# A change to a kernel

A Trainium2 kernel in raw Bass. Each change is traced through the code before it is run; then its result is given, and at the end why.

## The inputs

The reference program's inputs, by name, type and shape:

~~~text
x: float32 [1250, 1024]
src: int32 [20000]
dst: int32 [20000]
L0_gnn_W: float32 [4, 1024, 256]
L0_gnn_a_l: float32 [4, 256]
L0_gnn_a_r: float32 [4, 256]
L0_ffn_rail_maker: float32 [4, 64, 16, 16]
L0_ffn_rail_up_proj: float32 [4, 64, 64, 16]
L0_ffn_w_cproj: float32 [1024, 16384]
L1_gnn_W: float32 [1024, 1024]
L1_gnn_b: float32 [1024]
L1_ffn_w1s: float32 [1024, 256]
L1_ffn_w2s: float32 [1024, 256]
L1_ffn_w3s: float32 [256, 1024]
L1_ffn_W1: float32 [8, 1024, 256]
L1_ffn_W2: float32 [8, 1024, 256]
L1_ffn_W3: float32 [8, 256, 1024]
L1_ffn_Wg: float32 [1024, 8]
~~~

## The kernel

This version passes the check below. Parts that the changes do not touch are left out, as marked.

~~~python
from contextlib import ExitStack
import concourse.bass as bass
from concourse import mybir
F32 = mybir.dt.float32
F32R = mybir.dt.float32r
F16 = mybir.dt.float16
I32 = mybir.dt.int32
U16 = mybir.dt.uint16
ALU = mybir.AluOpType
ACT = mybir.ActivationFunctionType
AX = mybir.AxisListType
NODES = 1250
# ... lines 13 to 15 left out
P = 125
TILES = NODES // P
# ... lines 18 to 22 left out
BANK = 512
# ... lines 24 to 26 left out
PAIRS = RAILS // 2
EXPERTS = 8
INTER = 256
SLOT = 128
SLOTS = (NODES - EXPERTS) // SLOT + EXPERTS
# ... lines 32 to 69 left out
def opening(nc, ident, room, counts, ct, cnt, deg, indeg, X_all, x, w, a_l, a_r, z_d, el, er, src, dst, maker, up, combs, scales, spare, eps):
# ... lines 71 to 73 left out
    with ExitStack() as ctx:
# ... lines 75 to 87 left out
        begin, before = c.sb("begin", [TILES, 1], F32), c.sb("before", [TILES, TILES], F32)
# ... lines 89 to 116 left out
        ps_t = c.ps("ps_t", [128, 3, BANK])
# ... lines 118 to 130 left out
        x_turned, xt_set, z_sum, z_set = c.sem("x_turned"), c.sem("xt_set"), c.sem("z_sum"), c.sem("z_set")
# ... lines 132 to 139 left out
        with nc.Block() as block:
            @block.sync
            def _(sp):
# ... lines 143 to 147 left out
                sp.dma_start(up_c, up.rearrange("(o r) j h k -> (r j) o (h k)", r=8)).then_inc(weights_in, 16)
# ... lines 149 to 168 left out
            def _(pool):
                nc.gpsimd.memset(ident[:], 0.0).then_inc(ident_zero, 1)
                pool.wait_ge(ident_zero, 1)
                nc.gpsimd.affine_select(out=ident[:], in_=ident[:], compare_op=ALU.not_equal, fill=1.0, base=0,
# ... lines 173 to 196 left out
            def _(dve):
# ... lines 198 to 275 left out
                def comb_scales():
# ... lines 277 to 284 left out
                    nc.vector.tensor_scalar(scales["gelu"][:], two[:].bitcast(F32), 2.0 ** -COMB_UP / XN_UP, None, ALU.mult)
# ... lines 286 to 343 left out
            def _(pe):
                def turn(t):
                    pe.wait_ge(xn_set, t + 1)
                    if t >= 1:
                        pe.wait_ge(tu_ready, t)
                    for k in range(KT):
                        mm = nc.tensor.transpose(ps_t[:, k // 4, (k % 4) * 128:(k % 4) * 128 + P], xn[:, k * 128:(k + 1) * 128],
                                                 ident[0:P, 0:P])
                    mm.then_inc(x_turned, 1)
                def combine():
                    pe.wait_ge(spread_set, 2)
                    for o in range(OCTETS):
                        if o >= 3:
                            pe.wait_ge(comb_set, o - 2)
                        for h in range(HEADS):
                            mm = nc.tensor.matmul(ps_t[:, o % 3, h * 128:(h + 1) * 128],
# ... lines 360 to 374 left out
                nc.tensor.transpose(ps_z[0:2 * GROUPS, 0, 0:P], ends[:], ident[0:P, 0:P]).then_inc(ends_turned, 1)
                pe.wait_ge(ends_set, 1)
                nc.tensor.transpose(ps_z[0:TILES, 1, 0:2 * GROUPS], ends_col[:, 0:1].broadcast_to((2 * GROUPS, TILES)),
                                    ident[0:2 * GROUPS, 0:2 * GROUPS]).then_inc(ends_out, 1)
# ... lines 379 to 382 left out
                for t in range(TILES):
# ... lines 384 to 398 left out
                    if t == 0:
                        combine()
                        pe.wait_ge(comb_set, OCTETS)
                        turn(0)
                    pe.wait_ge(xt_set, t + 1)
                    half_z(t, 0)
                    pe.wait_ge(f_ready, t + 1)
                    for j in range(TILES):
                        mm = nc.tensor.transpose(ps_t[0:P, j // 4, (j % 4) * P:(j % 4 + 1) * P],
                                                 count_f[:, j * P:(j + 1) * P], ident[0:P, 0:P])
                    mm.then_inc(turned, 1)
                    half_z(t, 1)
                    if t + 1 < TILES:
                        turn(t + 1)
            @block.scalar
            def _(act):
# ... lines 415 to 417 left out
                def x_copy(t):
# ... lines 419 to 421 left out
                    for h in range(2):
                        cp = nc.scalar.copy(xt[t % 2][:, 4 * h:4 * h + 4, :],
                                            ps_t[:, h, :].rearrange("p (k f) -> p k f", f=128)[:, :, 0:P])
                    cp.then_inc(xt_set, 1)
                def z_copy(t, half):
# ... lines 427 to 430 left out
                    nc.scalar.copy(z[:, half * BANK:(half + 1) * BANK], ps_z[:, half, :]).then_inc(z_set, 1)
# ... lines 432 to 443 left out
                for t in range(TILES):
# ... lines 445 to 449 left out
                    if t == 0:
                        for o in range(OCTETS):
                            act.wait_ge(comb_sum, o + 1)
                            nc.scalar.copy(comb[:, o, :], ps_t[:, o % 3, :]).then_inc(comb_set, 1)
# ... lines 454 to 462 left out
                    for a, b in ((0, 4), (4, 8), (8, TILES)):
                        cp = nc.scalar.copy(ct[:, a:b, t * P:(t + 1) * P], ps_t[0:P, a // 4, 0:(b - a) * P]
# ... lines 465 to 473 left out
def attention(nc, X, ident, ct, cnt, z_d, el, er, deg, dis, stat_parts, spare, mean_var, std, rstd, eps):
# ... lines 475 to 480 left out
    with ExitStack() as ctx:
# ... lines 482 to 493 left out
        with ExitStack() as inner:
# ... lines 495 to 498 left out
            with nc.Block() as block:
# ... lines 500 to 532 left out
                def _(act):
                    def take_rows(n, row, h):
                        act.wait_ge(rows_turned, n + 1)
                        for a, w in ((0, 4), (4, 4), (8, TILES - 8)):
                            cp = nc.scalar.copy(row[:, h, a * P:(a + w) * P], ps_row[n % 2][0:P, a // 4, 0:w * P])
# ... lines 538 to 554 left out
                def _(pe):
                    def spread(n, col, h):
                        if n >= 2:
                            pe.wait_ge(rows_set, n - 1)
                        for t in range(TILES):
                            mm = nc.tensor.transpose(ps_row[n % 2][:, t // 4, (t % 4) * P:(t % 4 + 1) * P],
                                                     col[:, t, h:h + 1].broadcast_to((P, 128)), ident[0:P, 0:P])
# ... lines 562 to 577 left out
        def bank(g, d):
            return (g * HALF_T + d) % BANKS
        with nc.Block() as block:
            @block.vector
            def _(dve):
# ... lines 583 to 596 left out
                def take(g):
                    h, half = g // 2, g % 2
                    dve.wait_ge(used, (g + 1) * TILES)
                    a = bank(g, 0)
# ... lines 601 to 611 left out
                    for d in range(HALF_T):
                        b = bank(g, d)
# ... lines 614 to 667 left out
            def _(pe):
                pe.wait_ge(ones_set, 1)
                for m, (h, half, s) in enumerate(body):
# ... lines 671 to 674 left out
                    for d in range(HALF_T):
# ... lines 676 to 678 left out
                        mm = nc.tensor.matmul(ps_o[:, bank(g, d), 0:ZW], wt[m % DEEP][:, d * P:(d + 1) * P],
                                              zh[:, h, s, :], start=(s == 0), stop=(s == TILES - 1))
                    mm.then_inc(used, 1)
def rails(nc, X, mean_var, rstd, ident, combs, scales, cproj, stat_parts, w_land, row, next_scales, w_next, bias, std, eps, rooms, xt_d):
# ... lines 683 to 687 left out
    UNITS = PAIRS // 2
# ... lines 689 to 696 left out
    PARTS = ((0, 0, 2), (2, 4, 5), (0, 2, 4))
    TOP = {"b12": 0, "b11": 1, "b22": 2, "b21": 3}
    END = UNITS - 1
# ... lines 700 to 703 left out
    A_TURN = (0, 1, 0, 1, 2, 3, 2, 3)
    W_TURN = (0, 1, 2, 3, 2, 3, 4, 5)
    with ExitStack() as ctx:
# ... lines 707 to 770 left out
        with nc.Block() as block:
            @block.sync
            def _(sp):
# ... lines 774 to 817 left out
                def body(u, left):
# ... lines 819 to 832 left out
                    if left == 1:
                        sp.wait_ge(xs_in[0], 128 * UNITS - 64)
                        sp.wait_ge(xs_in[1], 128 * UNITS)
# ... lines 836 to 873 left out
            def _(act):
                def x_hi(t):
# ... lines 876 to 878 left out
                    nc.scalar.copy(by_four(stage[t % STAGES]["hi"]), turned(t)).then_inc(xt_hi_set, 1)
# ... lines 880 to 888 left out
                def gelu(name, j, before, room, junk_of):
                    bank, lo, hi = PARTS[j]
                    act.wait_ge(h_sum, before + j + 1)
                    if j == 0 and room is not None:
                        act.wait_ge(a_lo_set, room)
                    if j == 0 and junk_of is not None:
                        act.wait_ge(summed, junk_of)
                    if hi - lo == 2:
                        source = ps[:, 5 + bank:7 + bank, 0:2 * W].rearrange("p a (h f) -> p a h f", h=2)
                        to = raw[name][:, :, lo * P:hi * P].rearrange("p (a h) f -> p a h f", a=2)
                    else:
                        source = ps[:, 5 + bank, 0:HEADS * P].rearrange("p (h f) -> p h f", h=HEADS)
                        to = raw[name][:, :, lo * P:hi * P]
                    nc.scalar.activation(to, source, ACT.Gelu, scale=scales["gelu"][:, 0:1]).then_inc(gelu_set[name], 1)
# ... lines 903 to 926 left out
                def end_a_hi(p):
                    n, turn = 7 * END + p, 7 * END + A_TURN[p]
# ... lines 929 to 959 left out
                gelu("a11", 0, 0, None, None)
                gelu("a11", 1, 0, None, None)
                x_hi(TILES - 1)
                a_hi(0, 0, 0, 0)
                gelu("a11", 2, 0, None, None)
                a_hi(0, 0, 0, 1)
                w_hi(0, 1, 0)
                for j in range(3):
                    gelu("a21", j, 3, None, None)
                def body(u, b, left):
                    for q in range(7):
                        if q < 6:
                            a_hi(u, q + 1, b, 0)
                            a_hi(u, q + 1, b, 1)
                            if isinstance(u, int) and u == 0 and q == 0:
                                for j in range(3):
                                    gelu("a22", j, 6, None, None)
# ... lines 977 to 987 left out
                        if q == 1:
                            for j in range(3):
                                gelu("a12", j, 12 * u + 9, 14 * u + 2, 4 * u + 4)
                        if q == 2:
                            w_sum("b12", u + 1, "a21", 14 * u + 8)
                        if q == 4:
                            for j in range(3):
                                gelu("a21", j, 12 * u + 12, 14 * u + 8, 4 * u + 5)
                            w_sum("b11", u + 1, "a22", 14 * u + 12)
                        if q == 5:
                            for j in range(3):
                                gelu("a11", j, 12 * u + 15, 14 * u + 14, None)
                            w_sum("b22", u + 1, "a22", 14 * u + 12)
                        if q == 6:
                            for j in range(3):
                                gelu("a22", j, 12 * u + 18, 14 * u + 12, 4 * u + 7)
# ... lines 1004 to 1008 left out
                for j in range(3):
                    gelu("a12", j, 12 * END + 9, 14 * END + 2, 4 * END + 4)
# ... lines 1011 to 1019 left out
            def _(dve):
# ... lines 1021 to 1061 left out
                def end_a_lo(p):
                    part, turn = hid[(p + 1) % 2], 7 * END + A_TURN[p]
                    for piece in range(2):
                        dve.wait_ge(a_hi_set, 2 * turn + piece + 1)
# ... lines 1066 to 1293 left out
            def _(pe):
                pe.sem_inc(acc_sum, 10)
                def turn(t):
                    pe.wait_ge(xn_set, t + 1)
                    if t == 4:
                        pe.wait_ge(xt_lo_set, 1)
                    if t >= HALF_T:
                        pe.wait_ge(xt_lo_set, max(HALF_T, t - 1))
                    for k in range(KT):
                        mm = nc.tensor.transpose(ps[:, turn_bank(t) + k // 4, (k % 4) * P:(k % 4 + 1) * P],
                                                 xn[t % 2][:, k * 128:(k + 1) * 128], ident[0:P, 0:P])
                    mm.then_inc(xt_turned, 1)
                def hidden(name, j, before, turns):
                    pair, half = BLOCK[name]
                    bank, lo, hi = PARTS[j]
# ... lines 1309 to 1313 left out
                    for h in range(HEADS):
                        at = 5 + bank + (h // 2 if hi - lo == 2 else 0)
# ... lines 1316 to 1347 left out
                for t in range(TILES - 1):
                    turn(t)
# ... lines 1350 to 1352 left out
                turn(TILES - 1)
# ... lines 1354 to 1396 left out
def graph_layer(nc, X, mean_var, rstd, ident, w_part, row, scales, counts, dis, indeg, combs, stat_parts, std, eps, own_w1g, own_w2, Wg, w1s, w2s):
# ... lines 1398 to 1400 left out
    with ExitStack() as ctx:
# ... lines 1402 to 1440 left out
        with nc.Block() as block:
            @block.sync
            def _(sp):
# ... lines 1444 to 1448 left out
                sp.dma_start(own_w1g[:, :, INTER:INTER + EXPERTS], Wg.rearrange("(k p) f -> p k f", p=128)).then_inc(shared_in, 16)
                sp.dma_start(own_w1g[:, :, 0:INTER], w1s.rearrange("(k p) f -> p k f", p=128)).then_inc(shared_in, 16)
# ... lines 1451 to 1470 left out
            def _(act):
                def x_hi(t):
# ... lines 1473 to 1475 left out
                    for a in range(2):
                        cp_ = nc.scalar.copy(xt[t % 2]["hi"][:, 4 * a:4 * a + 4, :], ps_x[a][:, :, 0:P])
                    cp_.then_inc(xt_hi_set, 1)
                def count_hi(j):
# ... lines 1480 to 1482 left out
                    nc.scalar.copy(cp[j % RING][:], cnt[j % RING][:]).then_inc(c_hi_set, 1)
                def big_high():
                    act.wait_ge(big_set, 1)
                    nc.scalar.copy(big_hi[:], big[:]).then_inc(big_hi_set, 1)
                def pick_copy(half):
                    act.wait_ge(picked, half + 1)
                    nc.scalar.copy(h_pick[:, half, :], ps_x[half][0:PICKS].rearrange("p a f -> p (a f)")).then_inc(h_pick_set, 1)
# ... lines 1490 to 1515 left out
            def _(dve):
# ... lines 1517 to 1574 left out
                nc.vector.tensor_copy(own[:], ident[0:P, 0:P]).then_inc(own_set, 1)
# ... lines 1576 to 1631 left out
            def _(pe):
                def turn(t):
                    pe.wait_ge(xn_set, t + 1)
                    if t >= 1:
                        pe.wait_ge(xt_lo_set, t)
                    for k in range(KT):
                        mm = nc.tensor.transpose(ps_x[k // 4][:, k % 4, 0:P], xn[t % 2][:, k * 128:(k + 1) * 128],
                                                 ident[0:P, 0:P])
                    mm.then_inc(turned, 1)
                turn(0)
                for t in range(TILES):
                    pe.wait_ge(xt_lo_set, t + 1)
                    if t + 1 < TILES:
                        turn(t + 1)
# ... lines 1646 to 1686 left out
                    pe.wait_ge(h_pick_set, half + 1)
                    nc.tensor.matmul(ps_z[(TILES + j) % 3][:, half * BANK:(half + 1) * BANK], big_lo[:, j * P:(j + 1) * P],
                                     h_pick[:, half, :], start=False, stop=True).then_inc(summed, 1)
                for j in range(TILES):
                    pe.wait_ge(c_hi_set, j + 1)
                    aggregate(j, 0)
                    if j == 0:
                        pick_out(0)
                        aggregate(0, 1)
                        pick_out(1)
                        pe.wait_ge(big_lo_set, 1)
                        add_low(0, 0)
                        continue
                    if j == 1:
                        add_low(0, 1)
                    add_low(j, 0)
                    aggregate(j, 1)
                    add_low(j, 1)
def experts(nc, X, mean_var, rstd, ident, own_w1g, own_w2, w3s, W1, W2, W3, xn_d, out):
    TE = [P, TILES, EXPERTS]
    RING = 3
    XN = 3
    with ExitStack() as ctx:
        c = Core(nc, ctx, "ffn")
        logits = c.sb("logits", TE, F32)
        tokens, slot_expert = c.sb("tokens", [SLOT, SLOTS], I32), c.sb("slot_expert", [1, SLOTS], I32)
        xn = [c.sb(f"xn{k}", [P, DIM], F32) for k in range(XN)]
        xt = [c.sb(f"xt{k}", [128, KT, SLOT], F32) for k in range(2)]
        own_w3 = c.sb("own_w3", [128, 2, DIM], F32)
        w12 = [c.sb(f"w12_{k}", [128, KT, 2 * INTER], F32) for k in range(RING)]
        w3 = [c.sb(f"w3_{k}", [128, 2, DIM], F32) for k in range(RING)]
        gelu_f = [c.sb(f"gelu{k}", [SLOT, INTER], F32) for k in range(2)]
        gate_f = [c.sb(f"gate{k}", [SLOT, INTER], F32) for k in range(2)]
        own_gt = c.sb("own_gt", [128, TILES, 2, P], F32)
        gt = [c.sb(f"gt{k}", [128, 2, SLOT], F32) for k in range(2)]
        xg = [c.sb(f"xg{k}", [SLOT, DIM], F32) for k in range(2)]
        res = [c.sb(f"res{k}", [SLOT, DIM], F32) for k in range(2)]
        best, best_key = c.sb("best", [P, TILES], F32), c.sb("best_key", [P, TILES], F32)
        rank_i, rank = c.sb("rank_i", TE, I32), c.sb("rank", TE, F32)
        is_best, key, hot = c.sb("is_best", TE, F32), c.sb("key", TE, F32), c.sb("hot", TE, F32)
        upper, ones = c.sb("upper", [P, P], F32), c.sb("ones", [P, P], F32)
        cum = c.sb("cum", [P, TILES + 1, EXPERTS], F32)
        level_i, level = c.sb("level_i", [P, EXPERTS, TILES], I32), c.sb("level", [P, EXPERTS, TILES], F32)
        above = c.sb("above", [P, EXPERTS, TILES], F32)
        slots, upto, base = [c.sb(n, [P, EXPERTS], F32) for n in ("slots", "upto", "base")]
        order_i, order = c.sb("order_i", [P, EXPERTS, EXPERTS], I32), c.sb("order", [P, EXPERTS, EXPERTS], F32)
        counted = c.sb("counted", [P, EXPERTS, EXPERTS], F32)
        place1, place2, place3 = c.sb("place1", TE, F32), c.sb("place2", TE, F32), c.sb("place3", TE, F32)
        pos, pos_i = c.sb("pos", [P, TILES], F32), c.sb("pos_i", [P, TILES], I32)
        slot_i, slot = c.sb("slot_i", [1, SLOTS, EXPERTS], I32), c.sb("slot", [1, SLOTS, EXPERTS], F32)
        past = c.sb("past", [1, SLOTS, EXPERTS], F32)
        of_slot = c.sb("of_slot", [1, SLOTS], F32)
        node_i, node1 = c.sb("node_i", [P, TILES], I32), c.sb("node1", [P, TILES], F32)
        lane_i, lane = c.sb("lane_i", [P, SLOT], I32), c.sb("lane", [P, SLOT], F32)
        first_i, first = c.sb("first_i", [P, SLOTS], I32), c.sb("first", [P, SLOTS], F32)
        low_i, high_i = c.sb("low_i", [P, TILES], I32), c.sb("high_i", [P, TILES], I32)
        low, high = c.sb("low", [P, TILES], F32), c.sb("high", [P, TILES], F32)
        in_lane, in_slot = c.sb("in_lane", [P, TILES, SLOT], F32), c.sb("in_slot", [P, TILES, SLOTS], F32)
        put = c.sb("put", [P, TILES, SLOTS], F32)
        nobody, token_f = c.sb("nobody", [SLOT, SLOTS], F32), c.sb("token_f", [SLOT, SLOTS], F32)
# ... lines 1747 to 1752 stand in the diff
        xn_set, xn_stored = c.sem("xn_set"), [c.sem(f"xn_stored{k}") for k in range(XN)]
        turned, xt_set, up_sum = c.sem("turned"), c.sem("xt_set"), c.sem("up_sum")
        gelu_set, logits_set, gate_set = c.sem("gelu_set"), c.sem("logits_set"), c.sem("gate_set")
        g_turned, gt_set, y_sum, y_taken = c.sem("g_turned"), c.sem("gt_set"), c.sem("y_sum"), c.sem("y_taken")
        xs_stored = [c.sem(f"xs_stored{k}") for k in range(TILES)]
        blank, xg_in = c.sem("blank"), [c.sem(f"xg_in{k}") for k in range(2)]
        out_stored = [c.sem(f"out_stored{k}") for k in range(2)]
        made, upper_set, step, hot_set, ranked = [c.sem(n) for n in ("made", "upper_set", "step", "hot_set", "ranked")]
        put_set, slot_set = c.sem("put_set"), c.sem("slot_set")
        placed, tokens_set = c.sem("placed"), c.sem("tokens_set")
        UNITS = TILES + SLOTS
        with nc.Block() as block:
            @block.sync
            def _(sp):
                sp.dma_start(own_w3[:], w3s.rearrange("(k p) f -> p k f", p=128)).then_inc(own_in, 16)
                for t in range(TILES):
                    sp.wait_ge(xn_set, t + 1)
                    rows_to(sp, xn_d[t * P:(t + 1) * P, :], xn[t % XN][:], xn_stored[t % XN])
                sp.wait_ge(slot_set, 1)
                sources = [w.rearrange("e (k p) f -> e p k f", p=128) for w in (W1, W2, W3)]
                def load(s):
                    r = s % RING
                    which = sp.value_load(slot_expert[0:1, s:s + 1], min_val=0, max_val=EXPERTS - 1)
                    if s >= RING:
                        sp.wait_ge(up_sum, TILES + s - RING + 1)
                    sp.dma_start(w12[r][:, :, 0:INTER], sources[0][which]).then_inc(up_in[r], 16)
                    sp.dma_start(w12[r][:, :, INTER:2 * INTER], sources[1][which]).then_inc(up_in[r], 16)
                    if s >= RING:
                        sp.wait_ge(y_sum, 2 * (TILES + s - RING) + 2)
                    sp.dma_start(w3[r][:], sources[2][which]).then_inc(down_in[r], 16)
                for s in range(SLOTS):
                    load(s)
            @block.gpsimd
            def _(pool):
                nc.gpsimd.iota(rank_i[:], [[0, TILES], [-1, EXPERTS]], base=EXPERTS, channel_multiplier=0).then_inc(made, 1)
                nc.gpsimd.iota(level_i[:], [[0, EXPERTS], [SLOT, TILES]], base=0, channel_multiplier=0).then_inc(made, 1)
                nc.gpsimd.iota(order_i[:], [[-1, EXPERTS], [1, EXPERTS]], base=0, channel_multiplier=0).then_inc(made, 1)
                nc.gpsimd.iota(slot_i[:], [[1, SLOTS], [0, EXPERTS]], base=0, channel_multiplier=0).then_inc(made, 1)
                nc.gpsimd.iota(node_i[:], [[P, TILES]], base=1, channel_multiplier=1).then_inc(made, 1)
                nc.gpsimd.iota(lane_i[:], [[1, SLOT]], base=0, channel_multiplier=0).then_inc(made, 1)
                nc.gpsimd.iota(first_i[:], [[SLOT, SLOTS]], base=0, channel_multiplier=0).then_inc(made, 1)
                nc.gpsimd.memset(ones[:], 1.0).then_inc(made, 1)
                pool.wait_ge(made, 8)
                nc.gpsimd.affine_select(out=upper[:], in_=ones[:], compare_op=ALU.is_gt, fill=0.0, base=0,
                                        pattern=[[1, P]], channel_multiplier=-1).then_inc(upper_set, 1)
                for b in range(2):
                    nc.gpsimd.memset(xg[b][:], 0.0).then_inc(blank, 1)
                pool.wait_ge(blank, 2)
                for k in range(XN):
                    pool.wait_ge(xn_stored[k], 32 * ((TILES - 1 - k) // XN + 1))
                pool.wait_ge(tokens_set, 1)
                def gather(s):
                    if s >= 2:
                        pool.wait_ge(turned, 2 * (TILES + s - 2) + 2)
                    nc.gpsimd.indirect_dma_start(out=xg[s % 2][:], out_offset=None, in_=xn_d,
                                                 in_offset=bass.IndirectOffsetOnAxis(ap=tokens[:, s:s + 1], axis=0),
                                                 bounds_check=NODES - 1, oob_is_err=False).then_inc(xg_in[s % 2], 16)
                def scatter(s):
                    pool.wait_ge(y_taken, 2 * (TILES + s) + 2)
                    nc.gpsimd.indirect_dma_start(out=out, out_offset=bass.IndirectOffsetOnAxis(ap=tokens[:, s:s + 1], axis=0),
                                                 in_=res[s % 2][:], in_offset=None, bounds_check=NODES - 1,
                                                 oob_is_err=False, compute_op=ALU.add).then_inc(out_stored[s % 2], 16)
                gather(0)
                gather(1)
                for t in range(TILES):
                    pool.wait_ge(xs_stored[t], 32)
                gather(2)
                for s in range(SLOTS):
                    if s + 3 < SLOTS:
                        gather(s + 3)
                    scatter(s)
                for b in range(2):
                    pool.wait_ge(out_stored[b], 16 * ((SLOTS - 1 - b) // 2 + 1))
            @block.scalar
            def _(act):
                def x_copy(u):
                    n = P if u < TILES else SLOT
                    for h in range(2):
                        act.wait_ge(turned, 2 * u + h + 1)
                        if u >= 2:
                            act.wait_ge(up_sum, u - 1)
                        nc.scalar.copy(xt[u % 2][:, 4 * h:4 * h + 4, 0:n], ps_t[h][:, :, 0:n]).then_inc(xt_set, 1)
                def gelu(u):
                    n = P if u < TILES else SLOT
                    act.wait_ge(up_sum, u + 1)
                    if u >= 2:
                        act.wait_ge(gate_set, u - 1)
                    nc.scalar.activation(gelu_f[u % 2][0:n, :], ps_a[u % 2][0:n, 0:INTER], ACT.Gelu).then_inc(gelu_set, 1)
# ... lines 1841 to 1859 stand in the diff
                for t in range(TILES):
                    store(t)
                x_copy(TILES)
                gelu(TILES)
                x_copy(TILES + 1)
                for u in range(TILES, UNITS):
                    g_copy(u)
                    if u + 1 < UNITS:
                        gelu(u + 1)
                    if u + 2 < UNITS:
                        x_copy(u + 2)
            @block.vector
            def _(dve):
                n = [0]
                def chain(ins):
                    n[0] += 1
                    ins.then_inc(step, 1)
                    dve.wait_ge(step, n[0])
                def bc(a, shape, axis):
                    return a.unsqueeze(axis).broadcast_to(shape)
                def normalise(t):
                    if t >= XN:
                        dve.wait_ge(turned, 2 * (t - XN) + 2)
                        dve.wait_ge(xn_stored[t % XN], 32 * (t // XN))
                    nc.vector.tensor_scalar(xn[t % XN][:], X[:, t, :], mean_var[:, t, 0:1], rstd[:, t:t + 1],
                                            ALU.subtract, ALU.mult).then_inc(xn_set, 1)
                def gate(u):
                    m = P if u < TILES else SLOT
                    dve.wait_ge(gelu_set, u + 1)
                    if u < TILES:
                        nc.vector.tensor_copy(logits[:, u, :], ps_a[u % 2][0:P, INTER:INTER + EXPERTS]).then_inc(logits_set, 1)
                    if u >= 2:
                        dve.wait_ge(g_turned, u - 1)
                    nc.vector.tensor_tensor(gate_f[u % 2][0:m, :], gelu_f[u % 2][0:m, :], ps_b[u % 2][0:m, 0:INTER],
                                            ALU.mult).then_inc(gate_set, 1)
                def own_out(t):
                    for h in range(2):
                        cols = slice(h * BANK, (h + 1) * BANK)
                        dve.wait_ge(y_sum, 2 * t + h + 1)
                        nc.vector.tensor_tensor(X[:, t, cols], ps_y[0:P, h, :], X[:, t, cols], ALU.add).then_inc(y_taken, 1)
                def slot_out(s):
                    u = TILES + s
                    if s >= 2:
                        dve.wait_ge(out_stored[s % 2], 16 * ((s - 2) // 2 + 1))
                    for h in range(2):
                        cols = slice(h * BANK, (h + 1) * BANK)
                        dve.wait_ge(y_sum, 2 * u + h + 1)
                        nc.vector.tensor_copy(res[s % 2][:, cols], ps_y[:, h, :]).then_inc(y_taken, 1)
                normalise(0)
                normalise(1)
                normalise(2)
                dve.wait_ge(made, 8)
                for a, b in ((rank, rank_i), (level, level_i), (order, order_i), (node1, node_i), (lane, lane_i), (first, first_i)):
                    nc.vector.tensor_copy(a[:], b[:])
                nc.vector.tensor_copy(slot[:], slot_i[:])
                chain(nc.vector.memset(cum[:, 0, :], 0.0))
                for u in range(TILES):
                    gate(u)
                    if u + 3 < TILES:
                        normalise(u + 3)
                dve.wait_ge(logits_set, TILES)
                chain(nc.vector.tensor_reduce(best[:], logits[:], AX.X, ALU.max))
                chain(nc.vector.tensor_tensor(is_best[:], logits[:], bc(best[:], TE, 2), ALU.is_equal))
                chain(nc.vector.tensor_tensor(key[:], is_best[:], rank[:], ALU.mult))
                chain(nc.vector.tensor_reduce(best_key[:], key[:], AX.X, ALU.max))
                nc.vector.tensor_tensor(hot[:], key[:], bc(best_key[:], TE, 2), ALU.is_equal).then_inc(hot_set, 1)
                own_out(0)
                dve.wait_ge(ranked, 1)
                all_of = ps_b[0][0:P, 0:TILES * EXPERTS].rearrange("p (t e) -> p t e", e=EXPERTS)
                rank_of = ps_a[0][0:P, 0:TILES * EXPERTS].rearrange("p (t e) -> p t e", e=EXPERTS)
                for t in range(TILES):
                    chain(nc.vector.tensor_tensor(cum[:, t + 1, :], cum[:, t, :], all_of[:, t, :], ALU.add))
                chain(nc.vector.tensor_tensor(above[:], level[:], bc(cum[:, TILES, :], [P, EXPERTS, TILES], 2), ALU.is_lt))
                chain(nc.vector.tensor_reduce(slots[:], above[:], AX.X, ALU.add))
                chain(nc.vector.scalar_tensor_tensor(counted[:], order[:], 0.0, bc(slots[:], [P, EXPERTS, EXPERTS], 1),
                                                     ALU.is_le, ALU.mult))
                chain(nc.vector.tensor_reduce(upto[:], counted[:], AX.X, ALU.add))
                chain(nc.vector.tensor_tensor(past[:], slot[:], bc(upto[0:1, :], [1, SLOTS, EXPERTS], 1), ALU.is_ge))
                chain(nc.vector.tensor_reduce(of_slot[:], past[:], AX.X, ALU.add))
                nc.vector.tensor_scalar(slot_expert[:], of_slot[:], float(EXPERTS - 1), None, ALU.min).then_inc(slot_set, 1)
                own_out(1)
                chain(nc.vector.tensor_tensor(base[:], upto[:], slots[:], ALU.subtract))
                chain(nc.vector.tensor_tensor(place1[:], cum[:, 0:TILES, :], rank_of, ALU.add))
                chain(nc.vector.scalar_tensor_tensor(place2[:], bc(base[:], TE, 1), float(SLOT), place1[:], ALU.mult, ALU.add))
                chain(nc.vector.tensor_tensor(place3[:], place2[:], hot[:], ALU.mult))
                chain(nc.vector.tensor_reduce(pos[:], place3[:], AX.X, ALU.add))
                chain(nc.vector.tensor_copy(pos_i[:], pos[:]))
                nc.vector.tensor_scalar(low_i[:], pos_i[:], SLOT - 1, None, ALU.bitwise_and)
                chain(nc.vector.tensor_scalar(high_i[:], pos_i[:], 4096 - SLOT, None, ALU.bitwise_and))
                nc.vector.tensor_copy(high[:], high_i[:])
                chain(nc.vector.tensor_copy(low[:], low_i[:]))
                chain(nc.vector.tensor_tensor(in_slot[:], bc(first[:], [P, TILES, SLOTS], 1), bc(high[:], [P, TILES, SLOTS], 2),
                                              ALU.is_equal))
                nc.vector.tensor_tensor(put[:], in_slot[:], bc(node1[:], [P, TILES, SLOTS], 2), ALU.mult)
                nc.vector.tensor_tensor(in_lane[:], bc(lane[:], [P, TILES, SLOT], 1), bc(low[:], [P, TILES, SLOT], 2),
                                        ALU.is_equal).then_inc(put_set, 1)
                own_out(2)
                dve.wait_ge(placed, 1)
                chain(nc.vector.tensor_scalar(nobody[:], ps_a[1][:, 0:SLOTS], 0.0, float(2 * NODES), ALU.is_equal, ALU.mult))
                chain(nc.vector.scalar_tensor_tensor(token_f[:], ps_a[1][:, 0:SLOTS], -1.0, nobody[:], ALU.add, ALU.add))
                nc.vector.tensor_copy(tokens[:], token_f[:]).then_inc(tokens_set, 1)
                for t in range(3, TILES):
                    own_out(t)
                gate(TILES)
                for s in range(SLOTS):
                    if s + 1 < SLOTS:
                        gate(TILES + s + 1)
# ... lines 1967 to 1973 stand in the diff
                    else:
# ... lines 1975 to 1982 stand in the diff
                        for k in range(4):
                            mm = nc.tensor.transpose(ps_t[h][:, k, 0:m], x[0:m, (4 * h + k) * 128:(4 * h + k + 1) * 128],
                                                     ident[0:m, 0:m])
                        mm.then_inc(turned, 1)
                def up(u):
# ... lines 1988 to 1993 stand in the diff
                    else:
                        m, s = SLOT, u - TILES
                        pe.wait_ge(up_in[s % RING], 32 * (s // RING + 1))
                        wa, wb = w12[s % RING][:, :, 0:INTER], w12[s % RING][:, :, INTER:2 * INTER]
                    na = INTER + EXPERTS if u < TILES else INTER
                    for k in range(KT):
                        pe.wait_ge(xt_set, 2 * u + k // 4 + 1)
                        nc.tensor.matmul(ps_a[b][0:m, 0:na], xt[b][:, k, 0:m], wa[:, k, :], start=(k == 0), stop=(k == KT - 1))
# ... lines 2002 to 2015 stand in the diff
                    pe.wait_ge(gt_set, u + 1)
                    if u < TILES:
                        g, w = own_gt[:, u], own_w3
                        if u == 0:
                            pe.wait_ge(own_in, 16)
                    else:
                        s = u - TILES
                        g, w = gt[u % 2], w3[s % RING]
                        pe.wait_ge(down_in[s % RING], 16 * (s // RING + 1))
                    for h in range(2):
                        if u >= 1:
                            pe.wait_ge(y_taken, 2 * (u - 1) + h + 1)
                        for k in range(2):
# ... lines 2029 to 2043 stand in the diff
                nc.tensor.matmul(ps_a[0][0:P, 0:TILES * EXPERTS], upper[:], flat, start=True, stop=True)
                nc.tensor.matmul(ps_b[0][0:P, 0:TILES * EXPERTS], ones[:], flat, start=True, stop=True).then_inc(ranked, 1)
                down(1)
                down(2)
                pe.wait_ge(put_set, 1)
                for t in range(TILES):
                    mm = nc.tensor.matmul(ps_a[1][:, 0:SLOTS], in_lane[:, t, :], put[:, t, :], start=(t == 0), stop=(t == TILES - 1))
# ... lines 2051 to 2065 stand in the diff
    def scratch(name, shape, dt=F32):
        return nc.dram_tensor(name, shape, dt, kind="Internal").ap()
    counts = scratch("counts", (NODES, NODES), U16)
    z_d = scratch("z_d", (NODES, DIM))
    xn_d = scratch("xn_d", (NODES, DIM))
    xt_d = scratch("xt_d", (2, 128, TILES, RAILS // 8 * P), F16)
    with ExitStack() as ctx:
        keep = Core(nc, ctx, "keep")
        X_all = keep.sb("X", [128, TILES, DIM], F32)
        X = X_all[0:P]
        ident = keep.sb("ident", [128, 128], F32)
        mean_var, rstd = keep.sb("mean_var", [P, TILES, 2], F32), keep.sb("rstd", [P, TILES], F32)
        el, er = keep.sb("el", [P, TILES, HEADS], F32), keep.sb("er", [P, TILES, HEADS], F32)
        dis = keep.sb("dis", [P, TILES], F32)
        stat_parts = keep.sb("stat_parts", [P, TILES, 2, 6], F32)
        scales = {n: keep.sb(f"scale_{n}", [128, 1], F32) for n in ("gelu", "hidden", "out")}
        deg, indeg = keep.sb("deg", [P, TILES], F32), keep.sb("indeg", [P, TILES], F32)
        std, eps = keep.sb("std", [P, TILES], F32), keep.sb("eps", [P, 1], F32)
        spare = [keep.sb("own_w1g", [128, KT * (INTER + EXPERTS)], F32), keep.sb("own_w2", [128, KT * INTER], F32)]
        own_w1g, own_w2 = [room[:].rearrange("p (k f) -> p k f", k=KT) for room in spare]
        early = ctx.enter_context(ExitStack())
        c = Core(nc, early, "early")
        combs = {n: c.sb(f"comb_{n}", [128, RAILS // 8, HEADS, 128], F16) for n in ("hi", "lo")}
        with ExitStack() as counting:
            c = Core(nc, counting, "counts")
            room = c.sb("room", [128, 2 * TILES * NODES], U16)
            ct, cnt = [room[0:P, k * TILES * NODES:(k + 1) * TILES * NODES].rearrange("p (t d) -> p t d", t=TILES) for k in range(2)]
            opening(nc, ident, room, counts, ct, cnt, deg, indeg, X_all, x, W0, a_l, a_r, z_d, el, er, src, dst, maker, up, combs, scales, spare, eps)
            attention(nc, X, ident, ct, cnt, z_d, el, er, deg, dis, stat_parts, spare, mean_var, std, rstd, eps)
        recycle(nc)
        c = Core(nc, early, "carried")
        w_land = [c.sb(f"w_land{k}", [128, HEADS, DIM], F32) for k in range(2)]
        w_part = {n: w_land[k][:].rearrange("p k d -> p (k d)").bitcast(F16).rearrange("p (k d) -> p k d", k=KT)
                  for k, n in enumerate(("hi", "lo"))}
        row = c.sb("row", [128, DIM], F32)
        next_scales = {n: c.sb(n, [128, 1], I32 if n.endswith("up") else F32) for n in ("w_up", "w_down", "h_up", "h_down")}
        rails(nc, X, mean_var, rstd, ident, combs, scales, cproj, stat_parts, w_land, row, next_scales, W1g, b1g, std, eps, spare, xt_d)
        graph_layer(nc, X, mean_var, rstd, ident, w_part, row, next_scales, counts, dis, indeg, combs, stat_parts, std, eps, own_w1g, own_w2, Wg, w1s, w2s)
        early.close()
        recycle(nc)
        experts(nc, X, mean_var, rstd, ident, own_w1g, own_w2, w3s, W1, W2, W3, xn_d, out)
def kernel(x, src, dst, L0_gnn_W, L0_gnn_a_l, L0_gnn_a_r, L0_ffn_rail_maker, L0_ffn_rail_up_proj, L0_ffn_w_cproj,
           L1_gnn_W, L1_gnn_b, L1_ffn_w1s, L1_ffn_w2s, L1_ffn_w3s, L1_ffn_W1, L1_ffn_W2, L1_ffn_W3, L1_ffn_Wg):
    import numpy as np
    import concourse.bacc as bacc
    from concourse.bass_utils import run_bass_kernel_spmd
    laid = {
        "x": np.asarray(x),
        "src": np.asarray(src).reshape(CHUNKS, P).T,
        "dst": np.asarray(dst).reshape(CHUNKS, P).T,
        "W0": np.asarray(L0_gnn_W).transpose(1, 0, 2).reshape(DIM, DIM),
        "a_l": np.asarray(L0_gnn_a_l).reshape(DIM),
        "a_r": np.asarray(L0_gnn_a_r).reshape(DIM),
        "maker": np.asarray(L0_ffn_rail_maker).transpose(1, 3, 0, 2),
        "up": np.asarray(L0_ffn_rail_up_proj).transpose(1, 3, 0, 2),
        "cproj": np.asarray(L0_ffn_w_cproj).T,
        "W1g": np.asarray(L1_gnn_W).T,
        "b1g": np.asarray(L1_gnn_b),
        "w1s": np.asarray(L1_ffn_w1s), "w2s": np.asarray(L1_ffn_w2s), "w3s": np.asarray(L1_ffn_w3s),
        "W1": np.asarray(L1_ffn_W1), "W2": np.asarray(L1_ffn_W2), "W3": np.asarray(L1_ffn_W3),
# ... lines 2126 to 2135 left out
~~~

## The check

Each version is built for the chip and then run in the instruction-level simulator with its race detector on. The run must end, and the outputs must be finite and agree with the reference within bounds. A version can fail by a data race, a semaphore race, a deadlock, NaN or inf, wrong values, a read of memory that it has not written, or a refusal by the build. The simulator fills memory that was never written with NaN and refuses most reads of bytes that still belong to an earlier tile. The race detector takes semaphore waits and drains, with what follows from them, as order. Queue order serves between TensorE's matmuls and transposes, except in the row-tile case below; on another engine it does not order a compute instruction's write after an earlier compute instruction's read, whatever the distance. It also counts as data races, when nothing orders them, two engines on one PSUM bank and 32-partition quadrant, reads included; two matmuls from different row tiles of one tiling mode into one bank and quadrant; and two Pool instructions in which different Q7 cores both read or both write the same 16 partitions, the cores being counted from each operand's start partition. A wait on an engine's compute instruction covers its earlier compute instructions. Most reads of SBUF or PSUM bytes last written under another tensor's name are refused, padding included.

## Change 1, to the kernel above

~~~diff
--- before.py
+++ after.py
@@ -1747,6 +1747,7 @@
         ps_t = [c.ps(f"ps_t{k}", [128, 4, 128]) for k in range(2)]
         ps_a = [c.ps(f"ps_a{k}", [SLOT, BANK]) for k in range(2)]
         ps_b = [c.ps(f"ps_b{k}", [SLOT, BANK]) for k in range(2)]
+        ps_g = [bank[:, INTER:2 * INTER].rearrange("p (k f) -> p k f", f=128) for bank in ps_b]
         ps_y = c.ps("ps_y", [SLOT, 2, BANK])
         own_in = c.sem("own_in")
         up_in, down_in = [c.sem(f"up_in{k}") for k in range(RING)], [c.sem(f"down_in{k}") for k in range(RING)]
@@ -1841,19 +1842,19 @@
                 def g_copy(u):
                     act.wait_ge(g_turned, u + 1)
                     if u < TILES:
-                        nc.scalar.copy(own_gt[:, u], ps_t[0][:, 0:2, 0:P]).then_inc(gt_set, 1)
+                        nc.scalar.copy(own_gt[:, u], ps_g[u % 2][:, :, 0:P]).then_inc(gt_set, 1)
                     else:
                         if u >= TILES + 2:
                             act.wait_ge(y_sum, 2 * (u - 2) + 2)
-                        nc.scalar.copy(gt[u % 2][:], ps_t[0][:, 0:2, :]).then_inc(gt_set, 1)
+                        nc.scalar.copy(gt[u % 2][:], ps_g[u % 2]).then_inc(gt_set, 1)
                 def store(t):
                     act.wait_ge(y_taken, 2 * t + 2)
                     rows_to(act, out[t * P:(t + 1) * P, :], X[:, t, :], xs_stored[t])
                 x_copy(0)
                 for u in range(TILES):
+                    gelu(u)
                     if u + 1 < TILES:
                         x_copy(u + 1)
-                    gelu(u)
                     if u >= 1:
                         g_copy(u - 1)
                 g_copy(TILES - 1)
@@ -1967,7 +1968,7 @@
                     slot_out(s)
             @block.tensor
             def _(pe):
-                def turn(u, g_done):
+                def turn(u):
                     if u < TILES:
                         pe.wait_ge(xn_set, u + 1)
                         x, m = xn[u % XN], P
@@ -1975,8 +1976,6 @@
                         s = u - TILES
                         pe.wait_ge(xg_in[s % 2], 16 * (s // 2 + 1))
                         x, m = xg[s % 2], SLOT
-                    if g_done:
-                        pe.wait_ge(gt_set, g_done)
                     for h in range(2):
                         if u >= 1:
                             pe.wait_ge(xt_set, 2 * (u - 1) + h + 1)
@@ -1988,6 +1987,7 @@
                     b = u % 2
                     if u >= 2:
                         pe.wait_ge(gate_set, u - 1)
+                        pe.wait_ge(gt_set, u - 1)
                     if u < TILES:
                         m = P
                         wa, wb = own_w1g, own_w2
@@ -2002,14 +2002,14 @@
                         mm = nc.tensor.matmul(ps_b[b][0:m, 0:INTER], xt[b][:, k, 0:m], wb[:, k, :], start=(k == 0),
                                               stop=(k == KT - 1))
                     mm.then_inc(up_sum, 1)
-                def gate_turn(u, x_done):
+                def gate_turn(u):
                     m = P if u < TILES else SLOT
                     pe.wait_ge(gate_set, u + 1)
-                    pe.wait_ge(xt_set, x_done)
-                    if u >= 1:
-                        pe.wait_ge(gt_set, u)
+                    if u >= 2:
+                        pe.wait_ge(gt_set, u - 1)
                     for k in range(2):
-                        mm = nc.tensor.transpose(ps_t[0][:, k, 0:m], gate_f[u % 2][0:m, k * 128:(k + 1) * 128], ident[0:m, 0:m])
+                        mm = nc.tensor.transpose(ps_g[u % 2][:, k, 0:m], gate_f[u % 2][0:m, k * 128:(k + 1) * 128],
+                                                 ident[0:m, 0:m])
                     mm.then_inc(g_turned, 1)
                 def down(u):
                     m = P if u < TILES else SLOT
@@ -2029,15 +2029,15 @@
                             mm = nc.tensor.matmul(ps_y[0:m, h, :], g[:, k, :], w[:, k, h * BANK:(h + 1) * BANK], start=(k == 0),
                                                   stop=(k == 1))
                         mm.then_inc(y_sum, 1)
-                turn(0, 0)
+                turn(0)
                 for u in range(TILES):
+                    up(u)
                     if u + 1 < TILES:
-                        turn(u + 1, max(u - 1, 0))
-                    up(u)
+                        turn(u + 1)
                     if u >= 1:
-                        gate_turn(u - 1, 2 * min(u + 2, TILES))
+                        gate_turn(u - 1)
                 down(0)
-                gate_turn(TILES - 1, 2 * TILES)
+                gate_turn(TILES - 1)
                 pe.wait_ge(hot_set, 1)
                 pe.wait_ge(upper_set, 1)
                 flat = hot[:].rearrange("p t e -> p (t e)")
@@ -2051,15 +2051,15 @@
                 mm.then_inc(placed, 1)
                 for t in range(3, TILES):
                     down(t)
-                turn(TILES, TILES)
+                turn(TILES)
                 up(TILES)
-                turn(TILES + 1, TILES)
+                turn(TILES + 1)
                 for u in range(TILES, UNITS):
-                    gate_turn(u, 2 * min(u + 2, UNITS))
+                    gate_turn(u)
                     if u + 1 < UNITS:
                         up(u + 1)
                     if u + 2 < UNITS:
-                        turn(u + 2, u + 1)
+                        turn(u + 2)
                     down(u)
 def program(nc, out, x, src, dst, W0, a_l, a_r, maker, up, cproj, W1g, b1g, w1s, w2s, w3s, W1, W2, W3, Wg):
     Core.spent.clear()
~~~

### Trace

1. The hunks, in order.
- Hunk 1 adds `ps_g`, a view of columns 256 to 511 of each `ps_b[k]`, shape [128, 2, 128] fp32.
- Hunk 2: `g_copy` reads `ps_g[u % 2]` in place of `ps_t[0]`; in ScalarE's tile loop `gelu(u)` moves ahead of `x_copy(u + 1)`.
- Hunks 3 and 4: `turn` loses `g_done` and its wait on `gt_set`.
- Hunk 5: `up` gains `pe.wait_ge(gt_set, u - 1)` for u >= 2.
- Hunk 6: `gate_turn` loses the wait on `xt_set`, waits `gt_set >= u - 1`, and writes `ps_g[u % 2]`.
- Hunk 7: in TensorE's tile loop `up(u)` moves ahead of `turn(u + 1)`; calls lose their second argument.
- Hunk 8: the same argument removal in the slot loop.

2. The view. `INTER:2 * INTER` is columns 256 to 511 of a `BANK` = 512 tile, bytes 1024 to 2047 of the bank. No bank is added: `ps_t` 2, `ps_a` 2, `ps_b` 2, `ps_y` 2, 8 in all. A transpose writes `ps_g[b][:, k, 0:m]` from `gate_f[b][0:m, 128 columns]`, giving 128 partitions by m fp32 columns inside one bank. `g_copy` reads `0:P` for tiles and all 128 columns for slots, where m = `SLOT`; both are written by `gate_turn(u)` under the name `ps_b{b}` before `g_turned >= u + 1`. The Trainium skill, PSUM — Partial Sum Buffer, states that two engines collide on one bank and quadrant even at disjoint columns, so every user of `ps_b[b]` must now be ordered with the new writes and reads.

3. `ps_t` after the removed waits. Its users are now `turn` and `x_copy` only. `turn(u)` half h waits `xt_set >= 2 * (u - 1) + h + 1`, the increment of `x_copy(u - 1)` half h; `x_copy(u)` waits `turned >= 2 * u + h + 1`. The dropped `gt_set` and `xt_set` waits kept gate data and x data apart in `ps_t[0]`, where gate data no longer lands.

4. Tile loop, bank b = u % 2. Users in turn: `up(u)` writes, `gate(u)` reads on VectorE, `gate_turn(u)` writes, `g_copy(u)` reads on ScalarE, `up(u + 2)` writes.
- `gate(u)` waits `gelu_set >= u + 1`, and `gelu(u)` waits `up_sum >= u + 1`.
- `gate_turn(u)` waits `gate_set >= u + 1`, raised by the `tensor_tensor` that reads `ps_b`.
- `g_copy(u)` waits `g_turned >= u + 1`.
- `up(u + 2)` waits `gt_set >= u + 1`: u = 0 gives `up(2)` with 1, u = 7 gives `up(9)` with 8.
Can `gate_turn(0)` on bank 0 meet `gate(1)`? That read is on bank 1. The chain is closed at each link.

5. Accumulation bits. Can a transpose clear the bits of an open group in `ps_b[b]`? TensorE issues `up(u)`, `turn(u + 1)`, `gate_turn(u - 1)`; each `up` group runs from `start=(k == 0)` to its stop before another function issues, and `gate_turn(u - 1)` targets the other parity. The next group opens with `start`, which clears bits and leaves data. Sums are unaffected.

6. Cycles in the tile loop. TensorE: turn0, up0, turn1, up1, turn2, gate_turn0, up2, turn3, gate_turn1. ScalarE: x0, gelu0, x1, gelu1, x2, g0, gelu2, x3, g1. `up(2)` needs `gate_set >= 1`, `gt_set >= 1` and `xt_set >= 6`. g0 needs gate_turn0, issued before up2; x2 needs turn2 and `up_sum >= 1`; gelu1 needs up1. `turn(3)` needs `xn_set >= 4`, from `normalise(3)` after `gate(0)`, which waits `turned >= 2` and a store that needs only `xn_set >= 1`. Last trip: up9 needs `gt_set >= 8` from g7, which follows gelu8 and x9 and needs gate_turn7, issued in trip 8. Then gate_turn8, `down(0)` with `gt_set >= 1`, gate_turn9 with `gate_set >= 10` and `gt_set >= 8`. No wait points forward. `xt[u % 2]` is still guarded by `up_sum >= u - 1` in `x_copy`.

7. The ranking matmul into `ps_b[0]`. `nc.tensor.matmul(ps_b[0][0:P, 0:TILES * EXPERTS], ones[:], flat, ...)` writes bank 0, partitions 0 to 124, all four quadrants. The last earlier read of that bank is now `g_copy(8)`: `ps_g[0][:, :, 0:P]` on ScalarE, whose increment makes `gt_set` 9. Does TensorE know `gt_set >= 9` before this write?
- Direct waits so far: `up(9)` 8, `gate_turn(8)` 7, `down(0)` 1, `gate_turn(9)` 8. The highest is 8. Before the change `gate_turn(9, 20)` waited `gt_set >= 9`.
- Through ScalarE: trip 9 is now gelu9, g8, then g9. TensorE's `gate_set >= 10` follows `gelu_set >= 10`, which covers gelu9 and what precedes it. `xt_set >= 20` is x9, earlier still. g8 comes after both.
- Through `hot_set`: the VectorE chain waits `logits_set >= 10` and `step`, both its own; its newest ScalarE knowledge is gelu9.
- `upper_set` comes from GpSimd's constants.
The hunk's context runs from `pe.wait_ge(hot_set, 1)` to `flat = ...`, and the two matmuls follow at once with no wait between. `down(1)` and `down(2)` come afterwards and wait only 2 and 3. Nothing orders g8's read with the TensorE write on the same bank and quadrants, although the columns (256 up, against 0 to 79) are disjoint. This is a data race on every schedule, since no semaphore edge exists.

8. VectorE's read of that bank. After `dve.wait_ge(ranked, 1)`, `all_of[:, t, :]` reads `ps_b[0]`. `ranked` carries TensorE's knowledge, `gt_set >= 8`, and `own_out(0)` waits `y_sum` from `down(0)`, with no more. So ScalarE's g8 read and this VectorE read are unordered too, a second pair on one bank that the check counts.

9. Slot loop. `down(9)` waits `gt_set >= 10`, so g8 and g9 are done before `up(10)` and `up(11)`. `up(10)` against the `all_of` reads: `down(9)` waits `y_taken >= 18`, from `own_out(8)`, later on VectorE than those reads. `SLOTS` = 1242 // 128 + 8 = 17, `UNITS` = 27. TensorE issues gate_turn(u), up(u + 1), turn(u + 2), down(u). `up(u + 1)` waits `gt_set >= u`, g(u - 1) on its own bank, already waited by `down(u - 1)`. `turn(12)` needs `xt_set >= 24` from x11, issued before g10. At u = 26, `gate_turn` waits `gate_set >= 27` and `gt_set >= 25`, and `down(26)` waits 27, the final count. This loop is ordered and ends.

10. Weighing. Steps 2 to 6 and 9 show legal operands, written bytes, intact sums and no cycle. Step 7 shows one access to `ps_b[0]` outside the `up` chain that gained no wait: `g_copy(8)` against the ranking matmul, with TensorE at `gt_set >= 8` where 9 is needed. Step 8 follows it and has the same cause. The forecast is a PSUM bank conflict reported as a data race at the ranking matmul.

Verdict before the run: it fails with a data race (chance of passing: 4 in 100).

### Result

The version failed with a data race.

~~~text
PsumBankConflict: PSUM bank conflict (core 0): PE WRITE(ffn_ps_b0) and the earlier Activation READ(ffn_ps_b0) both use PSUM bank 4, partitions 0-31, and nothing orders them: the earlier instruction is Activation instruction #1012 and engine PE is only synchronized with Activation instructions through #1011.
Prior Instruction I-13460 : ACT TensorCopy wait:S[ffn_g_turned]>=9 out=[dt.float32@ffn_own_gt_set+2000:[[2500, 128], [1, 250]]] in=[dt.float32@ffn_ps_b0_set+256:[[512, 128], [128, 2], [1, 125]]]  update:S[ffn_gt_set]++1
Current Instruction I-14428 :  PE Matmult out=[dt.float32@ffn_ps_b0_set:[[512, 125], [1, 80]]] in=[dt.float32@ffn_hot_set:[[80, 125], [1, 80]], dt.float32@ffn_ones_set:[[125, 125], [1, 125]]] start_tensor_calc=True stop_tensor_calc=True tile_size=(128, 128) tile_position=(0, 0)  update:S[ffn_ranked]++1
~~~

## Trying a fix

Step 7 found this fault. The write to `ffn_ps_b0` that updates `ffn_ranked` is its ranking matmul; the prior read, waiting for `ffn_g_turned` at 9, is `g_copy(8)`. Activation #1012 is that read, while TensorE is synchronized only through #1011. TensorE needs `gt_set` at 9.

~~~diff
--- before.py
+++ after.py
@@ -2041,4 +2041,5 @@
                 pe.wait_ge(hot_set, 1)
                 pe.wait_ge(upper_set, 1)
+                pe.wait_ge(gt_set, TILES - 1)
                 flat = hot[:].rearrange("p t e -> p (t e)")
                 nc.tensor.matmul(ps_a[0][0:P, 0:TILES * EXPERTS], upper[:], flat, start=True, stop=True)
~~~

`TILES - 1` is 9, the count that `g_copy(8)` brings, so its read precedes the ranking matmul and, through `ranked`, VectorE's `all_of` read from step 8. `g_copy(8)` needs `gate_turn(8)`, issued earlier, so no cycle arises. `gate_set` at 10 already covers the older readers of `ps_a[0]` and `ps_a[1]`. `down(9)` covers the slot loop's start. The remaining risk is a second fault in the slot loop that the first one hid. Chance of passing: 92 in 100.

The patched version passed the check.

The pass confirms that nothing else on the simulated schedule trips the check; the patched version was not run on a chip. The patch cures the fault: the wait orders `g_copy(8)` before the write, and no part of the change is taken back. Standing before both matmuls, it also holds back the one into `ps_a[0]`, which does not need it, so that overlap with `g_copy(8)` is given up. No other place needs mending.

## Why change 1 failed

The rule comes from the Trainium skill, PSUM — Partial Sum Buffer: two engines that access one bank and quadrant at the same time collide, even at disjoint columns. Before the change `g_copy` read `ps_t[0]` and never touched `ps_b[0]`; the last reader there was `gate(8)` on VectorE, which the wait for `gate_set >= 10` covers.

On a chip an overlap would raise `PSUM_COLLISION` and could corrupt `own_gt`; `g_copy(8)` likely ends during the VectorE chain before `hot_set`, but nothing enforces it (not run).

The trace in hindsight. Step 7 decided it: it named the pair of accesses and the missing count before the run. Step 8's second pair was not reported, as the message names only the first conflict; the same wait closes it through `ranked`. The pass of the patched version, which differs by that one wait, bears out steps 2 to 6 and 9 for the simulator, not for the chip.

To carry over. When a buffer is moved into spare columns of a PSUM bank, list every instruction that touches that bank, including one-off uses outside the main loops, and check that waits, or what follows from them, order each with every new access that another engine makes to the same bank and quadrant.
